# A change to a kernel

A Trainium2 kernel in raw Bass. Each change is traced through the code before it is run; then its result is given, and at the end why.

## The inputs

From the reference program:

~~~python
kernel_name = 'mk_decoder_postln_d1_seqx_r4_4de6a4'
~~~

The reference program's inputs, by name, type and shape:

~~~text
x: float32 [4, 512, 512]
itok_BxS_13_99985: int32 [4, 512]
ctx_2048: float32 [4, 512, 512]
L0_attn_Wq: float32 [512, 512]
L0_attn_Wk: float32 [512, 512]
L0_attn_Wv: float32 [512, 512]
L0_attn_Wo: float32 [512, 512]
L0_attn_Wg1: float32 [512, 32]
L0_attn_Wg2: float32 [32, 512]
L0_attn_norm_weight: float32 [512]
L0_ffn_gate_weight: float32 [128, 512]
L0_ffn_gate_up_proj: float32 [48, 384, 512]
L0_ffn_down_proj: float32 [48, 512, 192]
L0_ffn_old_to_new: int32 [128]
~~~

## The kernel

This version passes the check below. Parts that the changes do not touch are left out, as marked.

~~~python
from contextlib import ExitStack
import numpy as np
import concourse.bass as bass
from concourse import mybir
F32 = mybir.dt.float32
F32R = mybir.dt.float32r
BF16 = mybir.dt.bfloat16
F16 = mybir.dt.float16
I32 = mybir.dt.int32
U32 = mybir.dt.uint32
ALU = mybir.AluOpType
ACT = mybir.ActivationFunctionType
AX = mybir.AxisListType
P = 128
D = 512
KC = D // P
# ... lines 17 to 20 left out
H, HD = 16, 32
G = D // P
HG = P // HD
RANK = 32
LN_EPS, RMS_EPS = 1e-5, 1e-6
# ... lines 26 to 30 left out
OLD, E2, TOPK = 128, 48, 8
HALF_D = D // 2
FI = 192
CAP = 192
HALF = CAP // 2
NA, NBB = 12, 16
GE = 8
# ... lines 38 to 43 left out
NEG = -1e30
TAKEN = -3e38
ATTN_PACK = [("eye", P, (P,)), ("cos", P, (CH, HD)), ("sin", P, (CH, HD)), ("dk", P, (H,)), ("lam", P, (G,)), ("nw", P, (KC,)),
             ("dq", P, (G, P)), ("block", P, (P,)), ("wg1", P, (KC, RANK))]
SORT_PACK = [("before", P, (P,)), ("ids", P, (NT,)), ("tile_no", P, (SLOT_T,)), ("n_iota", P, (E2,)),
             ("ab_iota", P, (NA + NBB,)), ("place_no", GE * NA, (NBB,)), ("diag8", GE * NA, (GE,))]
# ... lines 50 to 52 left out
    for name, rows, shape in parts:
# ... lines 54 to 57 left out
def shape_constants():
# ... lines 59 to 62 left out
    decay = np.where(diff[:, None, :] >= 0, np.exp(lam[None, :, None] * np.maximum(diff, 0)[:, None, :]), 0).astype(f)
# ... lines 64 to 88 left out
def build(nc, d):
    with ExitStack() as ctx:
        def sb(name, shape, dt=F32):
            return ctx.enter_context(nc.sbuf_tensor(name, shape, dt))
        def sem(name):
            return ctx.enter_context(nc.semaphore(name))
        def sem2(name):
            return [sem(name + "_even"), sem(name + "_odd")]
# ... lines 97 to 109 left out
        def whole(t):
            return t[(slice(None),) * len(t.shape)]
        arena = sb("arena", [P, ARENA])
        cut = [0]
        def take(name, shape, dt=F32):
            words = int(np.prod(shape[1:])) * mybir.dt.size(dt) // 4
            at, cut[0] = cut[0], cut[0] + (words + 7) // 8 * 8
            assert cut[0] <= ARENA, (name, cut[0])
            part = arena[0:shape[0], at:at + words]
            if dt != F32:
                part = part.bitcast(dt)
            axes = "abcd"[:len(shape) - 1]
            if len(axes) == 1:
                return part
            return part.rearrange(f"p ({' '.join(axes)}) -> p {' '.join(axes)}", **dict(zip(axes[1:], shape[2:])))
# ... lines 125 to 128 left out
        token_of_place_d = nc.dram_tensor("token_of_place", (E2 * CAP, 1), I32, kind="Internal").ap()
        eye, cos, sin, dk, lam, nw, dq, block_diag, wg1 = unpack("attn_pack", ATTN_PACK)
        before, ids, tile_no, n_iota, ab_iota, place_no, diag8 = unpack("sort_pack", SORT_PACK)
        raw = sb("raw", [P, 4, KC, D])
        w_hi = sb("w_hi", [P, 4, KC, D], F32R)
        w_lo = sb("w_lo", [P, 4, KC, D], F32R)
        x_hi = sb("x_hi", [P, KC, P], F32R); x_lo = sb("x_lo", [P, KC, P], F32R)
        o_hi = sb("o_hi", [P, KC, P], F32R); o_lo = sb("o_lo", [P, KC, P], F32R)
        wg2 = sb("wg2", [RANK, D])
        gatew = sb("gatew", [OLD, D])
        o2n_i = sb("o2n_i", [OLD, 1], I32)
        ones = sb("ones", [P, P])
        zero = sb("zero", [P, D])
        minus_half = sb("minus_half", [P, H])
        warm = sb("warm", [P, H])
        decay = take("decay", [P, H, P])
        xT = take("xT", [P, 2, KC, P])
        x_res = sb("x_res", [P, 2, D])
        q_act = take("q_act", [P, D]); k_act = take("k_act", [P, D])
# ... lines 148 to 161 stand in the diff
        gated = take("gated", [P, D])
        squares = take("squares", [P, D])
        ms = take("ms", [P, H]); ms_eps = take("ms_eps", [P, H]); rms_inv = take("rms_inv", [P, H])
# ... lines 165 to 190 left out
        slot_token = sb("slot_token", [P, SLOT_T], I32)
# ... lines 192 to 198 stand in the diff
        stat2 = take("stat2", [P, 6]); mv2 = take("mv2", [P, 2]); ve2 = take("ve2", [P, 1]); rstd2 = take("rstd2", [P, 1])
        x2o = take("x2o", [P, 4, ROW])
        x2T = take("x2T", [P, KC, P])
        router = sb("router", [P, KC, E2])
        o2n_f = sb("o2n_f", [OLD, 1])
        pick = sb("pick", [OLD, E2])
        kept_bias = sb("kept_bias", [P, E2])
        logits = take("logits", [P, E2])
        top8 = take("top8", [P, TOPK])
# ... lines 208 to 214 stand in the diff
        before_b = sb("before_b", [P, P], BF16)
# ... lines 216 to 240 left out
        wdn_hi = [w_hi[:, k, 0:2, :] for k in range(2)]
        wdn_lo = [w_hi[:, k, 2:4, :] for k in range(2)]
        by_parity = lambda z: z[:, :, :].rearrange("p k t -> p (k t)")[:, 0:2 * CAP].rearrange("p (a s) -> p a s", a=2)
        ha_hi, ha_lo, hc, hc_hi = by_parity(x_hi), by_parity(x_lo), by_parity(o_hi), by_parity(o_lo)
        place_token = take("place_token", [HALF, E2, 2], I32)
        cidx_g = take("cidx_g", [HALF, 2, 2], I32)
        cidx_s = take("cidx_s", [HALF, 2, 2], I32)
# ... lines 248 to 254 stand in the diff
        ye = take("ye", [HALF, 2, 2, D])
        cut[0] = 0
        y_all = take("y_all", [P, NT, D])
# ... lines 258 to 264 stand in the diff
        xT_in = sem2("xT_in")
        x_in = sem2("x_in")
        setup = sem("setup"); zeroed = sem("zeroed"); sort_v = sem("sort_v"); sort_p = sem("sort_p")
# ... lines 268 to 274 stand in the diff
        q_turned = sem("q_turned"); k_turned = sem("k_turned")
        qT_copied = sem("qT_copied"); qT_decayed = sem("qT_decayed"); kT_copied = sem("kT_copied")
        g1_made = sem("g1_made"); g1_copied = sem("g1_copied"); gate_made = sem("gate_made"); gate_sig = sem("gate_sig")
        scored = sem("scored"); masked = sem("masked")
        add_made = sem("add_made"); add_cut = sem("add_cut"); st_decayed = sem("st_decayed"); st_new = sem("st_new")
        o_made = sem("o_made"); o_gated = sem("o_gated"); squared = sem("squared"); ms_made = sem("ms_made")
        ms_plus = sem("ms_plus"); rms_made = sem("rms_made"); o_normed = sem("o_normed")
        o_turned = sem("o_turned"); oT_copied = sem("oT_copied"); wo_made = sem("wo_made")
# ... lines 283 to 289 stand in the diff
        x2_turned = sem("x2_turned"); x2T_copied = sem("x2T_copied"); lg_made = sem("lg_made")
        router_v = sem("router_v"); rstep = sem("weights_v"); w_inverted = sem("w_inverted"); es_made = sem("es_made"); routed = sem("routed"); x2_kept = sem2("x2_kept")
        pick_v = sem("pick_v"); wo_scaled = sem("wo_scaled")
        wnat_in = sem("wnat_in"); tab_v = sem("tab_v"); pos_made = sem("pos_made"); hot_made = sem("hot_made")
        tab_made = sem("tab_made"); tab_cut = sem("tab_cut"); places_kept = sem("places_kept")
        c_half = sem("c_half"); tstep = sem("place_v"); hot_parts = sem("hot_parts")
# ... lines 296 to 302 stand in the diff
        def tiles_of_a(eng, step):
# ... lines 304 to 318 left out
        def at_least(eng, s, n):
            if not (isinstance(n, int) and n <= 0):
                eng.wait_ge(s, n)
# ... lines 322 to 351 left out
        def _(sp):
            sp.dma_start(whole(packs["sort_pack"]), d["sort_pack"]).then_inc(sort_in, 16)
# ... lines 354 to 358 left out
            sp.dma_start(whole(packs["attn_pack"]), d["attn_pack"]).then_inc(attn_in, 16)
            sp.dma_start(gatew[:, :], d["gate_weight"]).then_inc(gate_in, 16)
# ... lines 361 to 364 left out
            sp.dma_start(whole(decay), d["decay"]).then_inc(late_in, 16)
            sp.dma_start(spare_i[:, :], d["spare"]).then_inc(late_in, 16)
            for c in range(2):
# ... lines 368 to 374 stand in the diff
                    sp.dma_start(x1_d[r:r + P, :], zero[:, :]).then_inc(x1_kept[k], 16)
# ... lines 376 to 382 left out
            def a_tile(b, c, first, last):
                t = 4 * b + c
                if not first and not last:
                    bn, cn = next_of(b, c)
                    sp.wait_ge(g1_made, t)
                    sp.dma_start(xT[:, cn % 2], d["xT"][bass.ds(t + 1, 1)].rearrange("a p k t -> (a p) k t")).then_inc(xT_in[cn % 2], 16)
                if isinstance(t, int) and t == 1:
                    spare_rows()
                    sp.wait_ge(w_split, 4)
                    sp.dma_start(whole(raw), d["ctxw"]).then_inc(ctx_in, 16)
# ... lines 393 to 420 left out
            def keep_places(g):
                rows = token_of_place_d[bass.ds(g * GE * CAP, GE * CAP), :]
                sp.wait_ge(tab_cut, g + 1)
                sp.dma_start(rows.rearrange("(r b) a -> r (b a)", b=NBB), tab_i[:, :]).then_inc(places_kept, 16)
# ... lines 425 to 445 left out
        def _(pe):
            def three_passes(out, a_hi, a_lo, b_hi, b_lo, low=None, between=None):
                for i, (lhs, rhs) in enumerate(((a_hi, b_hi), (a_hi, b_lo), (a_lo, b_hi))):
                    if low and i == 2:
                        pe.wait_ge(*low)
                    for k in range(KC):
                        m = pe.matmul(out, lhs[:, k, :], rhs[:, k, :], start=(i == 0 and k == 0), stop=(i == 2 and k == KC - 1))
# ... lines 453 to 469 stand in the diff
                at_least(pe, add_cut, 3 * b + c)
                pe.wait_ge(xT_in[c % 2], 16 * (2 * b + c // 2 + 1))
                for k in range(KC):
                    m = pe.matmul(ps[0:RANK, PM, 0:P], wg1[:, k, :], xT[:, c % 2, k, :], start=(k == 0), stop=(k == KC - 1))
                m.then_inc(g1_made, 1)
            def turn_o(b, c):
# ... lines 476 to 478 left out
                for k in range(KC):
                    m = pe.transpose(ps[:, PT, k * P:(k + 1) * P], normed[:, k * P:(k + 1) * P], eye[:, :])
                m.then_inc(o_turned, 1)
            def project_o(b, c, now, cuts, between=None):
# ... lines 483 to 485 left out
                pe.wait_ge(gate_sig, now + 1)
                pe.wait_ge(add_cut, cuts)
                at_least(pe, r1_made, t)
                three_passes(ps[:, PM, :], o_hi, o_lo, w_hi[:, 3], w_lo[:, 3], between=between).then_inc(wo_made, 1)
            def a_tile(b, c, first, last):
                t = 4 * b + c
                bn, cn = next_of(b, c)
                pe.wait_ge(q_rotated, t + 1)
# ... lines 494 to 498 left out
                if not last:
                    project_v(bn, cn)
                gate_low(b, c)
                if not last:
                    project_q(bn, cn)
                pe.wait_ge(k_rotated, t + 1)
                pe.wait_ge(qT_copied, t + 1)
                pe.wait_ge(qT_decayed, t + 1)
                for g in range(G):
                    m = pe.transpose(ps[:, PT, g * P:(g + 1) * P], k_rot[:, g * P:(g + 1) * P], eye[:, :])
                m.then_inc(k_turned, 1)
# ... lines 510 to 519 stand in the diff
                    pe.wait_ge(k_decayed, 3 * b + c + 1)
                    pe.wait_ge(v_copied, t + 1)
                    pe.wait_ge(gate_sig, t + 1)
                    for g in range(G):
                        m = pe.matmul(ps[:, PM, g * P:(g + 1) * P], k_dec[:, c % 2, g * P:(g + 1) * P],
                                      v[:, c % 2, g * P:(g + 1) * P], start=True, stop=True)
                    m.then_inc(add_made, 1)
                if not last:
                    project_k(bn, cn)
                pe.wait_ge(v_copied, t + 1)
                pe.wait_ge(masked, 4 * t + G)
# ... lines 531 to 554 left out
            pe.matmul(ps[:, PO, 0:E1 * NT], before, flat, start=True, stop=True)
            pe.matmul(ps[:, PO, 64:64 + E1 * NT], ones[:, :], flat, start=True, stop=True).then_inc(sort_p, 1)
# ... lines 557 to 559 left out
            project_q(0, 0)
# ... lines 561 to 568 stand in the diff
            pe.wait_ge(late_in, 48)
# ... lines 570 to 572 left out
            BT, BS, BH, BY, BX, BL = 0, 1, 3, 4, 6, 7
# ... lines 574 to 577 left out
            def turn_x(p, k, place):
# ... lines 579 to 582 left out
                m.then_inc(xg1_turned, 1)
            def up(j, p, k):
# ... lines 585 to 587 left out
                for half in range(2):
                    cols = slice(half * HALF_D, (half + 1) * HALF_D)
                    three_passes(ps[:, BS + half, 0:HALF_D], x_hi, x_lo, expert_part(w_hi, e)[:, :, cols], expert_part(w_lo, e)[:, :, cols],
                                 (xg1_copied, 2 * k + p + 1)).then_inc(s_made, 1)
            def turn_h(p, k, half):
                pe.wait_ge(h1_made, 2 * (2 * k + p) + half + 1)
# ... lines 594 to 656 left out
            CT, CG, CY = 0, 2, 4
# ... lines 658 to 665 left out
            def c_up(p, k):
# ... lines 667 to 673 left out
                m.then_inc(gu_made[p], 1)
            def c_down(p, k):
# ... lines 676 to 678 left out
                for h in range(2):
                    cols = slice(h * HALF, (h + 1) * HALF)
# ... lines 681 to 686 left out
            def c_expert(n, p, k, left):
                first, last = is_first(n), left == 0
                c_up(p, k)
                if not last:
# ... lines 691 to 697 left out
        def _(act):
            def copy_v(b, c):
                t = 4 * b + c
# ... lines 701 to 721 stand in the diff
                act.activation(g1T[:, :], ps[0:RANK, PM, 0:P], ACT.Copy).then_inc(g1_copied, 1)
                act.wait_ge(k_turned, t + 1)
# ... lines 724 to 738 stand in the diff
                    act.wait_ge(ctx_in, 16)
                    act.wait_ge(k_made, NT)
                    for e in range(E1 - 1):
                        high_ctx(e)
                act.wait_ge(o_gated, t + 1)
                act.activation(squares[:, :], gated[:, :], ACT.Square).then_inc(squared, 1)
            def high_x(b, c):
                t = 4 * b + c
                act.wait_ge(xT_in[c % 2], 16 * (2 * b + c // 2 + 1))
                at_least(act, k_made, t)
                act.activation(whole(x_hi), xT[:, c % 2], ACT.Copy).then_inc(x_high, 1)
            def high_w(n):
                act.activation(w_hi[:, n], raw[:, n], ACT.Copy).then_inc(w_high, 1)
# ... lines 752 to 758 stand in the diff
            act.wait_ge(wqk_in, 32)
# ... lines 760 to 771 stand in the diff
            act.activation(whole(o_hi), ps[:, PT, :].rearrange("p (k t) -> p k t", k=KC), ACT.Copy).then_inc(o_high, 1)
            act.wait_ge(wo_made, NT)
            high_ctx(E1 - 1)
            BT, BS, BH, BX = 0, 1, 3, 6
            def high_x1(p, k):
                act.wait_ge(xg1_turned, 2 * k + p + 1)
# ... lines 778 to 794 stand in the diff
                act.activation(whole(o_hi).rearrange("p k t -> p (k t)"), ps[:, BH, :], ACT.Copy).then_inc(o_high, 1)
# ... lines 796 to 809 left out
            CT, CG, CY = 0, 2, 4
            def copy_x(p, k):
                act.wait_ge(c_turned[p], k + 1)
                act.activation(xgT[:, p, 0:2, :], ps[:, CT, 0:2 * CAP].rearrange("p (q s) -> p q s", q=2), ACT.Copy)\
                   .then_inc(c_copied, 1)
            def scale_y(p, k):
# ... lines 816 to 818 left out
                act.activation(ye[:, p, 0, :], ps[0:HALF, CY, :], ACT.Copy, scale=w_col[:, p, 0:1]).then_inc(y_scaled[p], 1)
            def c_expert(n, p, k, left):
# ... lines 821 to 828 stand in the diff
                    scale_y(1 - p, k - (1 - p))
                act.wait_ge(dn_in[p], 32 * (k + 1))
                at_least(act, dn_made[p], k)
                act.activation(wdn_hi[p][:, 0, :], wdn[p][:, 0, :], ACT.Copy)
                act.activation(wdn_hi[p][0:P // 2, 1, :], wdn[p][P // 2:P, 1, :], ACT.Copy)
                act.activation(wdn_hi[p][P // 2:P, 1, :], wdn[p][P // 2:P, 1, :], ACT.Copy).then_inc(dn_high, 1)
                act.wait_ge(h_made, 2 * (2 * k + p + 1))
                act.activation(ha_hi[:, p, :], h_a[:, p, :], ACT.Copy)
                act.activation(hc[0:P // 2, p, :], h_c[P // 2:P, p, :], ACT.Copy)
                act.activation(hc_hi[P // 2:P, p, :], h_c[P // 2:P, p, :], ACT.Copy).then_inc(h_high, 1)
# ... lines 839 to 847 left out
        def _(dve):
            dve.memset(ones[:, :], 1.0).then_inc(setup, 1)
            dve.memset(zero[:, :], 0.0).then_inc(zeroed, 1)
# ... lines 851 to 873 left out
            dve.tensor_reduce(tiles[:, :], whole(lot), AX.X, ALU.add).then_inc(sort_v, 1)
            dve.tensor_tensor(whole(rank), whole(rank), whole(total), ALU.subtract).then_inc(sort_v, 1)
            dve.wait_ge(sort_v, 10)
            dve.tensor_tensor_scan(tiles_cum[:, :], ones[:, 0:E1], tiles[:, :], 0.0, ALU.mult, ALU.add).then_inc(sort_v, 1)
# ... lines 878 to 892 left out
            dve.tensor_reduce(dest[:, :], whole(rank).rearrange("p e j -> p j e"), AX.X, ALU.add).then_inc(sort_v, 1)
# ... lines 894 to 899 left out
            dve.scalar_tensor_tensor(dest_i[:, :], row_i[:, :], float(SLOT_T), slot_i[:, :], ALU.mult, ALU.add).then_inc(sort_v, 1)
            dve.tensor_copy(ids_i[:, :], ids[:, :]).then_inc(sort_v, 1)
            def pick_rows():
                dve.wait_ge(gate_in, 32)
                dve.tensor_copy(o2n_f[:, :], o2n_i[:, :]).then_inc(pick_v, 1)
                dve.wait_ge(pick_v, 1)
# ... lines 906 to 922 stand in the diff
                    s = sin[:, c, a * HD // 2:(a + 1) * HD // 2].unsqueeze(1).to_broadcast([P, H, HD // 2])
                    m = dve.tensor_tensor(rv[:, :, a, :], xv[:, :, 1 - a, :], s, ALU.mult)
                m.then_inc(second, 1)
            def rotated_sum(b, c, which):
                t = 4 * b + c
                r1_, r2_, out, one, two, done, turned = (
                    (rot1_q, rot2_q, q_rot, q_r1, q_r2, q_rotated, q_turned),
                    (rot1_k, rot2_k, k_rot, k_r1, k_r2, k_rotated, k_turned))[which]
# ... lines 931 to 935 left out
                dve.tensor_tensor(out[:, :], r1_[:, :], r2_[:, :], ALU.add).then_inc(done, 1)
            def norm_o(b, c):
# ... lines 938 to 940 left out
                dve.tensor_tensor(normed[:, :].rearrange("p (h i) -> p h i", h=H), gated[:, :].rearrange("p (h i) -> p h i", h=H),
                                  rms_inv[:, :].unsqueeze(2).to_broadcast([P, H, HD]), ALU.mult).then_inc(o_normed, 1)
# ... lines 943 to 947 left out
            def layer_norm1(b, c):
# ... lines 949 to 952 left out
                dve.tensor_tensor(r1[:, :], ps[:, PM, :], x_res[:, c % 2, :], ALU.add).then_inc(r1_made, 1)
# ... lines 954 to 964 left out
            def a_tile(b, c, first, last):
                t = 4 * b + c
                bn, cn = next_of(b, c)
                dve.wait_ge(qT_copied, t + 1)
                dve.tensor_tensor(whole(q_decT), ps[:, PT, :].rearrange("p (g t) -> p g t", g=G), dq, ALU.mult)\
                   .then_inc(qT_decayed, 1)
                if not (isinstance(t, int) and t < 2):
# ... lines 972 to 981 stand in the diff
                    n = 3 * b + c
                    dve.wait_ge(add_made, n + 1)
                    at_least(dve, st_new, n)
                    dve.tensor_tensor(whole(state_add), ps[:, PM, :].rearrange("p (g t) -> p g t", g=G),
                                      block_diag[:, :].unsqueeze(1).to_broadcast([P, G, P]), ALU.mult).then_inc(add_cut, 1)
                    dve.wait_ge(add_cut, n + 1)
                    at_least(dve, o_made, t)
                    if c:
                        dve.wait_ge(st_decayed, 2 * b + c)
                        dve.tensor_tensor(state[:, c % 2], whole(state_add), whole(state_dec), ALU.add).then_inc(st_new, 1)
# ... lines 992 to 1005 stand in the diff
                if last:
                    for e in range(E1 - 1):
                        low_ctx(e)
# ... lines 1009 to 1015 stand in the diff
                at_least(dve, rms_made, t)
                dve.tensor_reduce(ms[:, :], squares[:, :].rearrange("p (h i) -> p h i", h=H), AX.X, ALU.add).then_inc(ms_made, 1)
            def low_x(b, c):
                t = 4 * b + c
                dve.wait_ge(x_high, t + 1)
                dve.tensor_tensor(whole(x_lo), xT[:, c % 2], whole(x_hi).bitcast(F32), ALU.subtract).then_inc(x_split, 1)
            def low_part(n):
                return dve.tensor_tensor(w_lo[:, n], raw[:, n], w_hi[:, n].bitcast(F32), ALU.subtract)
# ... lines 1024 to 1027 left out
            for i, n in enumerate((2, 0, 1)):
                dve.wait_ge(w_high, i + 1)
# ... lines 1030 to 1038 stand in the diff
            dve.wait_ge(late_in, 48)
            tiles_of_a(dve, a_tile)
# ... lines 1041 to 1045 left out
            low_ctx(E1 - 1)
            BT, BS, BH, BY, BL = 0, 1, 3, 4, 7
# ... lines 1048 to 1055 stand in the diff
            def route(p, k):
                j = 2 * k + p
                v0 = 4 * j
                dve.wait_ge(lg_made, 2 * k + p + 1)
                dve.tensor_tensor(logits[:, :], ps[:, BL, 0:E2], kept_bias[:, :], ALU.add).then_inc(router_v, 1)
                dve.wait_ge(router_v, v0 + 1)
                settle(dve)
                dve.max(top8[:, :], logits[:, :]).then_inc(router_v, 1)
# ... lines 1064 to 1070 stand in the diff
                                  whole(o_hi).bitcast(F32).rearrange("p k t -> p (k t)"), ALU.subtract).then_inc(h1_copied, 1)
            def low_x1(p, k):
                dve.wait_ge(x_high, NT + 2 * k + p + 1)
                dve.tensor_tensor(whole(x_lo).rearrange("p k t -> p (k t)"), ps[:, BT, :],
                                  whole(x_hi).bitcast(F32).rearrange("p k t -> p (k t)"), ALU.subtract).then_inc(xg1_copied, 1)
            def route_weights(p, k, place):
                j = 2 * k + p
                v0 = 4 * j
# ... lines 1079 to 1094 stand in the diff
                   .then_inc(routed, 1)
            def b_tile(j, p, k, left, place):
# ... lines 1097 to 1105 left out
                dve.tensor_tensor(r2[:, :], ps[:, BY, :], x1g[:, place, :], ALU.add).then_inc(r2_made, 1)
# ... lines 1107 to 1208 left out
            CT, CG, CY = 0, 2, 4
            LO, HI = slice(0, P // 2), slice(P // 2, P)
            def copy_x(p, k):
                dve.wait_ge(c_turned[p], k + 1)
                dve.tensor_copy(xgT[:, p, 2:4, :], ps[:, CT + 1, 0:2 * CAP].rearrange("p (q s) -> p q s", q=2))\
# ... lines 1214 to 1218 left out
            def scale_y(p, k):
                dve.wait_ge(dn_made[p], k + 1)
                dve.wait_ge(w_copied[p], k + 1)
                at_least(dve, y_added[p], 32 * k)
# ... lines 1223 to 1232 stand in the diff
                dve.wait_ge(g_made, 2 * (2 * k + p) + 2)
                dve.tensor_tensor(h_c[HI, p, :], ps[HI, CG + 1, 0:CAP], g_c[HI, :], ALU.mult).then_inc(h_made, 1)
                if not last:
# ... lines 1236 to 1238 left out
                if not last:
# ... lines 1240 to 1242 left out
                dve.tensor_tensor(wdn_lo[p][LO, 1, :], wdn[p][HI, 1, :], wdn_hi[p][HI, 1, :].bitcast(F32), ALU.subtract)\
# ... lines 1244 to 1246 left out
                dve.tensor_tensor(hc[HI, p, :], h_c[HI, p, :], hc_hi[HI, p, :].bitcast(F32), ALU.subtract).then_inc(h_split, 1)
# ... lines 1248 to 1255 left out
            for q in range(LAST):
# ... lines 1257 to 1266 left out
                dve.tensor_scalar(ve3[:, LT * q:LT * (q + 1)], mv3[:, LT * q:LT * (q + 1), 1], LN_EPS, None, ALU.add).then_inc(ve_made, 1)
                if q:
                    shift_of(q - 1)
            shift_of(LAST - 1)
# ... lines 1271 to 1277 stand in the diff
                pool.wait_ge(silu_, t + 1)
                pool.tensor_tensor(r1_[:, :].rearrange("p (h i) -> p h i", h=H), x[:, :].rearrange("p (h i) -> p h i", h=H),
                                   cos[:, c, :].unsqueeze(1).to_broadcast([P, H, HD]), ALU.mult).then_inc(one, 1)
            def decay_k(b, c):
                pool.wait_ge(k_rotated, 4 * b + c + 1)
                at_least(pool, add_made, 3 * b + max(c - 1, 0))
                pool.tensor_tensor(k_dec[:, c % 2, :].rearrange("p (h i) -> p h i", h=H), k_rot[:, :].rearrange("p (h i) -> p h i", h=H),
                                   dk[:, :].unsqueeze(2).to_broadcast([P, H, HD]), ALU.mult).then_inc(k_decayed, 1)
            def rstd1_of(b, c):
# ... lines 1287 to 1289 left out
                pool.tensor_scalar(ve1[:, :], mv1[:, 1:2], 1.0, LN_EPS, ALU.mult, ALU.add).then_inc(ve_made, 1)
                pool.wait_ge(ve_made, t + 1)
                at_least(pool, x1_made, t)
                pool.tensor_tensor(rstd1[:, :], ve1[:, :], minus_half[:, 0:1], ALU.pow).then_inc(rstd_made, 1)
# ... lines 1294 to 1302 left out
            def a_tile(b, c, first, last):
                t = 4 * b + c
                bn, cn = next_of(b, c)
# ... lines 1306 to 1309 left out
                if not last:
                    cosines(bn, cn, 0)
                if not last:
                    name_slots(t + 1)
                if not last:
                    cosines(bn, cn, 1)
                    if cn < CH - 1:
                        decay_k(bn, cn)
                if not first:
# ... lines 1319 to 1325 stand in the diff
            pool.wait_ge(attn_in, 16)
# ... lines 1327 to 1419 left out
def kernel(**inputs):
# ... lines 1421 to 1424 left out
    def rows(w):
# ... lines 1426 to 1453 left out
~~~

## The check

Each version is built for the chip and then run in the instruction-level simulator with its race detector on. The run must end, and the outputs must be finite and agree with the reference within bounds. A version can fail by a data race, a semaphore race, a deadlock, NaN or inf, wrong values, a read of memory that it has not written, or a refusal by the build. The simulator fills memory that was never written with NaN and refuses most reads of bytes that still belong to an earlier tile. The race detector takes semaphore waits and drains, with what follows from them, as order. Queue order serves between TensorE's matmuls and transposes, except in the row-tile case below; on another engine it does not order a compute instruction's write after an earlier compute instruction's read, whatever the distance. It also counts as data races, when nothing orders them, two engines on one PSUM bank and 32-partition quadrant, reads included; two matmuls from different row tiles of one tiling mode into one bank and quadrant; and two Pool instructions in which different Q7 cores both read or both write the same 16 partitions, the cores being counted from each operand's start partition. A wait on an engine's compute instruction covers its earlier compute instructions. Most reads of SBUF or PSUM bytes last written under another tensor's name are refused, padding included.

## Change 1, to the kernel above

~~~diff
--- before.py
+++ after.py
@@ -148,14 +148,15 @@
         rot1_q = take("rot1_q", [P, D]); rot1_k = take("rot1_k", [P, D])
         rot2_q = take("rot2_q", [P, D]); rot2_k = take("rot2_k", [P, D])
         q_rot = take("q_rot", [P, D]); k_rot = take("k_rot", [P, D])
+        by_place = lambda z: z.rearrange("p (g j) t -> p j g t", j=HG)
         k_dec = take("k_dec", [P, 2, D])
         v = take("v", [P, 2, D])
-        q_blocks = take("q_blocks", [P, G, HG, P])
+        qT = take("qT", [P, G, P])
         q_decT = take("q_decT", [P, G, P])
         kT = take("kT", [P, G, P])
         weighted = take("weighted", [P, H, P])
         g1T = take("g1T", [RANK, P])
-        sig_gate = take("sig_gate", [P, D])
+        tanh_gate = take("tanh_gate", [P, D])
         state = take("state", [P, 2, G, P])
         state_dec = take("state_dec", [P, G, P])
         state_add = take("state_add", [P, G, P])
@@ -192,7 +193,6 @@
         idx_g = sb("idx_g", [P, 2], I32)
         idx_s = sb("idx_s", [P, 2], I32)
         x1g = take("x1g", [P, 4, D])
-        sig_s = take("sig_s", [P, D])
         s_act = take("s_act", [P, D])
         h1 = take("h1", [P, D])
         r2 = take("r2", [P, D])
@@ -208,7 +208,7 @@
         marked = take("marked", [P, E2])
         neg_max = take("neg_max", [P, 1])
         es = take("es", [P, E2]); es1 = take("es1", [P, E2]); es_inv = take("es_inv", [P, E2])
-        expo = take("expo", [P, E2])
+        expo = take("expo", [P, E2]); expo2 = take("expo2", [P, E2])
         chosen = take("chosen", [P, E2])
         w_sum = take("w_sum", [P, 1]); w_inv = take("w_inv", [P, 1])
         not_chosen = take("not_chosen", [P, E2])
@@ -248,7 +248,6 @@
         xg = take("xg", [HALF, 2, 2, ROW])
         xgT = take("xgT", [P, 2, KC, CAP])
         w_col = take("w_col", [HALF, 2, 2])
-        sig_a = take("sig_a", [P, CAP]); sig_c = take("sig_c", [P, CAP])
         g_a = take("g_a", [P, CAP]); g_c = take("g_c", [P, CAP])
         h_a = take("h_a", [P, 2, CAP])
         h_c = take("h_c", [P, 2, CAP])
@@ -258,7 +257,7 @@
         stat3 = sb("stat3", [P, NT, 6]); mv3 = sb("mv3", [P, NT, 2]); ve3 = sb("ve3", [P, NT]); rstd3 = sb("rstd3", [P, NT])
         shift3 = sb("shift3", [P, NT])
         ps = ctx.enter_context(nc.psum_tensor("ps", [P, 8, 512], F32))
-        PQ, PK, PV, PT, PS0, PO, PM = 0, 1, 2, 3, 4, 6, 7
+        PT, PX, PO, PM, PS = 0, 1, 2, 3, 4
         attn_in = sem("attn_in"); late_in = sem("late_in"); sort_in = sem("sort_in"); gate_in = sem("gate_in"); ctx_in = sem("ctx_in"); wqk_in = sem("wqk_in"); wv_in = sem("wv_in"); wo_in = sem("wo_in")
         w_high = sem("w_high"); w_split = sem("w_split"); x_high = sem("x_high"); x_split = sem("x_split")
         o_high = sem("o_high")
@@ -268,7 +267,7 @@
         slot_sorted = sem("slot_sorted"); slots_cleared = sem("slots_cleared"); slots_named = sem("slots_named"); name_set = sem("name_set")
         rows_cleared = sem("rows_cleared")
         v_made = sem("v_made"); q_made = sem("q_made"); k_made = sem("k_made")
-        v_copied = sem("v_copied"); q_sig = sem("q_sig"); k_sig = sem("k_sig")
+        v_copied = sem("v_copied")
         q_silu = sem("q_silu"); k_silu = sem("k_silu")
         q_r1 = sem("q_r1"); k_r1 = sem("k_r1"); q_r2 = sem("q_r2"); k_r2 = sem("k_r2")
         q_rotated = sem("q_rotated"); k_rotated = sem("k_rotated"); k_decayed = sem("k_decayed")
@@ -283,7 +282,7 @@
         r1_made = sem("r1_made"); stat_made = sem("stat_made"); mv_made = sem("mv_made")
         ve_made = sem("ve_made"); rstd_made = sem("rstd_made"); x1_made = sem("x1_made"); x1_kept = sem2("x1_kept")
         slot_token_in = sem("slot_token_in"); idx_g_set = sem("idx_g_set"); idx_s_set = sem("idx_s_set"); x1_got = sem2("x1_got")
-        xg1_turned = sem("xg1_turned"); xg1_copied = sem("xg1_copied"); s_made = sem("s_made"); s_sig = sem("s_sig")
+        xg1_turned = sem("xg1_turned"); xg1_copied = sem("xg1_copied"); s_made = sem("s_made")
         s_silu = sem("s_silu"); h1_made = sem("h1_made"); h1_turned = sem("h1_turned"); h1_copied = sem("h1_copied")
         y1_made = sem("y1_made"); r2_made = sem("r2_made")
         x2_made = sem("x2_made")
@@ -296,7 +295,7 @@
         tab_masked = sem("tab_masked"); tab_step = sem("tab_step"); passed = sem("passed")
         gu_in = sem2("gu_in"); dn_in = sem2("dn_in"); place_token_in = sem("place_token_in"); cg_set = sem("cg_set"); cs_set = sem("cs_set")
         got = sem2("got"); c_turned = sem2("c_turned"); c_copied = sem("c_copied"); w_copied = sem2("w_copied")
-        gu_made = sem2("gu_made"); c_sig = sem("c_sig"); g_made = sem("g_made"); h_made = sem("h_made")
+        gu_made = sem2("gu_made"); g_made = sem("g_made"); h_made = sem("h_made")
         dn_made = sem2("dn_made"); dn_split = sem2("dn_split"); dn_high = sem("dn_high"); h_high = sem("h_high"); h_split = sem("h_split"); y_scaled = sem2("y_scaled"); y_added = sem2("y_added"); y_seeded = sem2("y_seeded")
         y_in = [sem("y_in_" + str(q)) for q in range(4)]; shift_made = sem("shift_made")
         out_made = sem("out_made"); out_kept = sem("out_kept")
@@ -368,7 +367,7 @@
                 sp.dma_start(x_res[:, c, :], d["x"][c * P:(c + 1) * P, :]).then_inc(x_in[c % 2], 16)
             sp.wait_ge(late_in, 48)
             sp.dma_start(token_of_slot_d.rearrange("(p j) a -> p (j a)", p=P), spare_i[:, :]).then_inc(slots_cleared, 16)
-            sp.wait_ge(zeroed, 2)
+            sp.wait_ge(zeroed, 1)
             def spare_rows():
                 for k in range(2):
                     r = TOK + k * P
@@ -453,17 +452,17 @@
                         if between:
                             between(i * KC + k)
                 return m
-            def project(n, bank, made, done, b, c):
+            def project(n, made, read, times, b, c):
                 t = 4 * b + c
                 pe.wait_ge(x_split, t + 1)
-                at_least(pe, done, t)
-                three_passes(ps[:, bank, :], x_hi, x_lo, w_hi[:, n], w_lo[:, n]).then_inc(made, 1)
+                at_least(pe, read, times)
+                three_passes(ps[:, PX, :], x_hi, x_lo, w_hi[:, n], w_lo[:, n]).then_inc(made, 1)
             def project_q(b, c):
-                project(0, PQ, q_made, q_silu, b, c)
+                project(0, q_made, v_copied, 4 * b + c + 1, b, c)
             def project_k(b, c):
-                project(1, PK, k_made, k_silu, b, c)
+                project(1, k_made, q_silu, 4 * b + c + 1, b, c)
             def project_v(b, c):
-                project(2, PV, v_made, v_copied, b, c)
+                project(2, v_made, k_silu, 4 * b + c, b, c)
             def gate_low(b, c):
                 t = 4 * b + c
                 at_least(pe, r1_made, t - 1)
@@ -510,10 +509,12 @@
                 pe.wait_ge(g1_copied, t + 1)
                 pe.matmul(ps[:, PM, :], g1T[:, :], wg2[:, :], start=True, stop=True).then_inc(gate_made, 1)
                 pe.wait_ge(kT_copied, t + 1)
+                at_least(pe, masked, 4 * t)
                 for g in range(G):
-                    at_least(pe, masked, 4 * t + max(g - 1, 0))
-                    pe.matmul(ps[:, PS0 + g % 2, :], kT[:, g, :], q_blocks[:, g, :, :].rearrange("p a b -> p (a b)"),
-                              start=True, stop=True).then_inc(scored, 1)
+                    for j in range(HG):
+                        rows = slice(j * HD, (j + 1) * HD)
+                        m = pe.matmul(ps[:, PS + j, g * P:(g + 1) * P], kT[rows, g, :], qT[rows, g, :], start=True, stop=True)
+                m.then_inc(scored, 1)
                 if not first:
                     turn_o(*last_of(b, c))
                 if c < CH - 1:
@@ -561,8 +562,8 @@
             project_k(0, 0)
             pe.wait_ge(pick_v, 2)
             for k in range(KC):
-                pe.matmul(ps[:, PS0, k * E2:(k + 1) * E2], gatew[:, k * P:(k + 1) * P], pick[:, :], start=True, stop=True)
-            pe.matmul(ps[:, PS0, KC * E2:(KC + 1) * E2], ones[:, :], pick[:, :], start=True, stop=True).then_inc(sort_p, 1)
+                pe.matmul(ps[:, PS, k * E2:(k + 1) * E2], gatew[:, k * P:(k + 1) * P], pick[:, :], start=True, stop=True)
+            pe.matmul(ps[:, PS, KC * E2:(KC + 1) * E2], ones[:, :], pick[:, :], start=True, stop=True).then_inc(sort_p, 1)
             pe.wait_ge(pick_v, 4)
             pe.wait_ge(sort_v, 5)
             pe.wait_ge(attn_in, 16)
@@ -701,21 +702,18 @@
                 act.wait_ge(v_made, t + 1)
                 if not (isinstance(t, int) and t < 2):
                     act.wait_ge(o_made, t - 1)
-                act.activation(v[:, c % 2, :], ps[:, PV, :], ACT.Copy).then_inc(v_copied, 1)
-            def sigmoids(b, c, which):
-                t = 4 * b + c
-                bank, buf, made, done, free = ((PQ, q_act, q_made, q_sig, q_rotated), (PK, k_act, k_made, k_sig, k_rotated))[which]
+                act.activation(v[:, c % 2, :], ps[:, PX, :], ACT.Copy).then_inc(v_copied, 1)
+            def silus(b, c, which):
+                t = 4 * b + c
+                buf, made, done, free = ((q_act, q_made, q_silu, q_rotated), (k_act, k_made, k_silu, k_rotated))[which]
                 act.wait_ge(made, t + 1)
                 at_least(act, free, t)
-                act.activation(buf[:, :], ps[:, bank, :], ACT.Sigmoid).then_inc(done, 1)
+                act.activation(buf[:, :], ps[:, PX, :], ACT.Silu).then_inc(done, 1)
             def a_tile(b, c, first, last):
                 t = 4 * b + c
                 bn, cn = next_of(b, c)
                 act.wait_ge(q_turned, t + 1)
-                for j in range(HG):
-                    rows = slice(j * HD, (j + 1) * HD)
-                    m = act.activation(q_blocks[rows, :, j, :], ps[rows, PT, :].rearrange("p (g t) -> p g t", g=G), ACT.Copy)
-                m.then_inc(qT_copied, 1)
+                act.activation(whole(qT), ps[:, PT, :].rearrange("p (g t) -> p g t", g=G), ACT.Copy).then_inc(qT_copied, 1)
                 if not last:
                     copy_v(bn, cn)
                 act.wait_ge(g1_made, t + 1)
@@ -724,15 +722,15 @@
                 act.activation(whole(kT), ps[:, PT, :].rearrange("p (g t) -> p g t", g=G), ACT.Copy).then_inc(kT_copied, 1)
                 act.wait_ge(gate_made, t + 1)
                 at_least(act, o_gated, t)
-                act.activation(sig_gate[:, :], ps[:, PM, :], ACT.Sigmoid).then_inc(gate_sig, 1)
-                if not last:
-                    sigmoids(bn, cn, 0)
+                act.activation(tanh_gate[:, :], ps[:, PM, :], ACT.Tanh, scale=0.5).then_inc(gate_sig, 1)
+                if not last:
+                    silus(bn, cn, 0)
                 if not first:
                     act.wait_ge(o_turned, t)
                     at_least(act, wo_made, t - 1)
                     act.activation(whole(o_hi), ps[:, PT, :].rearrange("p (k t) -> p k t", k=KC), ACT.Copy).then_inc(o_high, 1)
                 if not last:
-                    sigmoids(bn, cn, 1)
+                    silus(bn, cn, 1)
                 if split_ahead(b, c):
                     high_x(*next_of(bn, cn))
                 if last:
@@ -752,7 +750,7 @@
             def high_ctx(e):
                 act.activation(w_hi[:, e], raw[:, e], ACT.Copy).then_inc(w_high, 1)
             act.wait_ge(setup, 2)
-            act.activation(warm[:, :], minus_half[:, :], ACT.Sigmoid)
+            act.activation(warm[:, :], minus_half[:, :], ACT.Silu)
             high_x(0, 0)
             act.wait_ge(wv_in, 16)
             high_w(2)
@@ -760,12 +758,11 @@
             high_w(0)
             high_w(1)
             copy_v(0, 0)
-            sigmoids(0, 0, 0)
-            sigmoids(0, 0, 1)
+            silus(0, 0, 0)
+            silus(0, 0, 1)
             high_x(0, 1)
             act.wait_ge(wo_scaled, 1)
             high_w(3)
-            act.wait_ge(zeroed, 2)
             tiles_of_a(act, a_tile)
             act.wait_ge(o_turned, NT)
             act.wait_ge(wo_made, NT - 1)
@@ -778,17 +775,17 @@
                 at_least(act, s_made, 2 * (2 * k + p))
                 act.activation(whole(x_hi).rearrange("p k t -> p (k t)"), ps[:, BT, :], ACT.Copy).then_inc(x_high, 1)
             def front(p, k):
-                at_least(act, s_silu, 2 * (2 * k + p))
+                at_least(act, h1_made, 2 * (2 * k + p))
                 for half in range(2):
                     cols = slice(half * HALF_D, (half + 1) * HALF_D)
                     act.wait_ge(s_made, 2 * (2 * k + p) + half + 1)
-                    act.activation(sig_s[:, cols], ps[:, BS + half, 0:HALF_D], ACT.Sigmoid).then_inc(s_sig, 1)
+                    act.activation(s_act[:, cols], ps[:, BS + half, 0:HALF_D], ACT.Silu).then_inc(s_silu, 1)
             def copy_x2(p, k):
                 act.wait_ge(x2_turned, 2 * k + p + 1)
                 act.activation(whole(x2T).rearrange("p k t -> p (k t)"), ps[:, BX, :], ACT.Copy).then_inc(x2T_copied, 1)
             def exps(p, k):
                 act.wait_ge(router_v, 4 * (2 * k + p) + 4)
-                act.activation(es[:, :], logits[:, :], ACT.Sigmoid, bias=neg_max[:, 0:1]).then_inc(es_made, 1)
+                act.activation(es[:, :], logits[:, :], ACT.Tanh, bias=neg_max[:, 0:1], scale=0.25).then_inc(es_made, 1)
             def b_tile(j, p, k, left, place):
                 act.wait_ge(h1_turned, 2 * k + p + 1)
                 at_least(act, y1_made, 2 * k + p)
@@ -821,8 +818,8 @@
                 first, last = is_first(n), left == 0
                 act.wait_ge(gu_made[p], k + 1)
                 at_least(act, h_made, 2 * (2 * k + p))
-                act.activation(sig_a[:, :], ps[:, CG, 0:CAP], ACT.Sigmoid)
-                act.activation(sig_c[0:P // 2, :], ps[0:P // 2, CG + 1, 0:CAP], ACT.Sigmoid).then_inc(c_sig, 1)
+                act.activation(g_a[:, :], ps[:, CG, 0:CAP], ACT.Silu).then_inc(g_made, 1)
+                act.activation(g_c[P // 2:P, :], ps[0:P // 2, CG + 1, 0:CAP], ACT.Silu).then_inc(g_made, 1)
                 if not last:
                     copy_x(1 - p, k + p)
                 if not first:
@@ -906,17 +903,15 @@
                 dve.tensor_scalar(pick[:, :], n_iota[:, :], o2n_f[:, 0:1], None, ALU.is_equal).then_inc(pick_v, 1)
             def keep_router():
                 dve.wait_ge(sort_p, 2)
-                dve.tensor_copy(whole(router).rearrange("p k n -> p (k n)"), ps[:, PS0, 0:KC * E2]).then_inc(pick_v, 1)
-                dve.tensor_scalar(kept_bias[:, :], ps[:, PS0, KC * E2:(KC + 1) * E2], -1.0, -NEG, ALU.add, ALU.mult).then_inc(pick_v, 1)
-            def silu(b, c, which):
-                t = 4 * b + c
-                bank, x, r2_, sig, done, second, rotated = (
-                    (PQ, q_act, rot2_q, q_sig, q_silu, q_r2, q_rotated),
-                    (PK, k_act, rot2_k, k_sig, k_silu, k_r2, k_rotated))[which]
-                dve.wait_ge(sig, t + 1)
+                dve.tensor_copy(whole(router).rearrange("p k n -> p (k n)"), ps[:, PS, 0:KC * E2]).then_inc(pick_v, 1)
+                dve.tensor_scalar(kept_bias[:, :], ps[:, PS, KC * E2:(KC + 1) * E2], -1.0, -NEG, ALU.add, ALU.mult).then_inc(pick_v, 1)
+            def sines(b, c, which):
+                t = 4 * b + c
+                x, r2_, done, second, rotated = (
+                    (q_act, rot2_q, q_silu, q_r2, q_rotated),
+                    (k_act, rot2_k, k_silu, k_r2, k_rotated))[which]
+                dve.wait_ge(done, t + 1)
                 at_least(dve, rotated, t)
-                dve.tensor_tensor(x[:, :], ps[:, bank, :], x[:, :], ALU.mult).then_inc(done, 1)
-                dve.wait_ge(done, t + 1)
                 xv = x[:, :].rearrange("p (h a i) -> p h a i", a=2, i=HD // 2)
                 rv = r2_[:, :].rearrange("p (h a i) -> p h a i", a=2, i=HD // 2)
                 for a in range(2):
@@ -972,10 +967,10 @@
                     finish_x1(*last_of(*last_of(b, c)))
                 if not first:
                     norm_o(*last_of(b, c))
-                for g in range(G):
-                    dve.wait_ge(scored, 4 * t + g + 1)
-                    dve.tensor_tensor(weighted[:, g * HG:(g + 1) * HG, :], ps[:, PS0 + g % 2, :].rearrange("p (h t) -> p h t", h=HG),
-                                      decay[:, g * HG:(g + 1) * HG, :], ALU.mult).then_inc(masked, 1)
+                dve.wait_ge(scored, t + 1)
+                for j in range(HG):
+                    dve.tensor_tensor(by_place(weighted)[:, j], ps[:, PS + j, :].rearrange("p (g t) -> p g t", g=G), by_place(decay)[:, j],
+                                      ALU.mult).then_inc(masked, 1)
                 if not first:
                     copy_o(*last_of(b, c))
                 if c < CH - 1:
@@ -992,14 +987,14 @@
                     else:
                         dve.tensor_copy(state[:, c % 2], whole(state_add)).then_inc(st_new, 1)
                 if not last:
-                    silu(bn, cn, 0)
+                    sines(bn, cn, 0)
                 if first:
                     dve.wait_ge(w_high, 4)
                     low_part(3).then_inc(w_split, 1)
                 if not last:
                     rotated_sum(bn, cn, 0)
                 if not last:
-                    silu(bn, cn, 1)
+                    sines(bn, cn, 1)
                     rotated_sum(bn, cn, 1)
                 if split_ahead(b, c):
                     low_x(*next_of(bn, cn))
@@ -1009,7 +1004,7 @@
                 dve.wait_ge(o_made, t + 1)
                 dve.wait_ge(gate_sig, t + 1)
                 at_least(dve, o_normed, t)
-                dve.tensor_tensor(gated[:, :], ps[:, PO, :], sig_gate[:, :], ALU.mult).then_inc(o_gated, 1)
+                dve.scalar_tensor_tensor(gated[:, :], tanh_gate[:, :], 1.0, ps[:, PO, :], ALU.add, ALU.mult).then_inc(o_gated, 1)
                 if not first:
                     layer_norm1(*last_of(b, c))
                 dve.wait_ge(squared, t + 1)
@@ -1030,9 +1025,9 @@
                 low_part(n).then_inc(w_split, 1)
             pick_rows()
             dve.wait_ge(attn_in, 16)
-            silu(0, 0, 0)
+            sines(0, 0, 0)
             rotated_sum(0, 0, 0)
-            silu(0, 0, 1)
+            sines(0, 0, 1)
             rotated_sum(0, 0, 1)
             keep_router()
             low_x(0, 1)
@@ -1048,8 +1043,6 @@
             def hidden(p, k, half):
                 n = 2 * (2 * k + p) + half
                 cols = slice(half * HALF_D, (half + 1) * HALF_D)
-                dve.wait_ge(s_sig, n + 1)
-                dve.tensor_tensor(s_act[:, cols], ps[:, BS + half, 0:HALF_D], sig_s[:, cols], ALU.mult).then_inc(s_silu, 1)
                 dve.wait_ge(s_silu, n + 1)
                 at_least(dve, h1_turned, 2 * k + p)
                 dve.tensor_tensor(h1[:, cols], ps[:, BS + half, 0:HALF_D], s_act[:, cols], ALU.mult).then_inc(h1_made, 1)
@@ -1064,7 +1057,7 @@
                 dve.wait_ge(router_v, v0 + 2)
                 settle(dve)
                 dve.match_replace(marked[:, :], top8[:, :], logits[:, :], TAKEN).then_inc(router_v, 1)
-                dve.tensor_scalar(neg_max[:, :], top8[:, 0:1], -1.0, None, ALU.mult).then_inc(router_v, 1)
+                dve.tensor_scalar(neg_max[:, :], top8[:, 0:1], -0.25, None, ALU.mult).then_inc(router_v, 1)
             def low_h(p, k):
                 dve.wait_ge(o_high, NT + 2 * k + p + 1)
                 dve.tensor_tensor(whole(o_lo).rearrange("p k t -> p (k t)"), ps[:, BH, :],
@@ -1079,16 +1072,18 @@
                 dve.wait_ge(router_v, v0 + 4)
                 dve.tensor_scalar(not_chosen[:, :], marked[:, :], TAKEN / 2, -1.0, ALU.is_le, ALU.add).then_inc(rstep, 1)
                 dve.wait_ge(es_made, 2 * k + p + 1)
-                r0 = 5 * j
+                r0 = 6 * j
                 dve.tensor_scalar(es1[:, :], es[:, :], -1.0, 1.0, ALU.mult, ALU.add).then_inc(rstep, 1)
                 dve.wait_ge(rstep, r0 + 2)
                 dve.reciprocal(es_inv[:, :], es1[:, :]).then_inc(rstep, 1)
                 dve.wait_ge(rstep, r0 + 3)
-                dve.tensor_tensor(expo[:, :], es[:, :], es_inv[:, :], ALU.mult).then_inc(rstep, 1)
+                dve.scalar_tensor_tensor(expo[:, :], es[:, :], 1.0, es_inv[:, :], ALU.add, ALU.mult).then_inc(rstep, 1)
                 dve.wait_ge(rstep, r0 + 4)
-                dve.scalar_tensor_tensor(chosen[:, :], marked[:, :], TAKEN / 2, expo[:, :], ALU.is_le, ALU.mult,
+                dve.tensor_tensor(expo2[:, :], expo[:, :], expo[:, :], ALU.mult).then_inc(rstep, 1)
+                dve.wait_ge(rstep, r0 + 5)
+                dve.scalar_tensor_tensor(chosen[:, :], marked[:, :], TAKEN / 2, expo2[:, :], ALU.is_le, ALU.mult,
                                          accum_out=w_sum[:, :]).then_inc(rstep, 1)
-                dve.wait_ge(rstep, r0 + 5)
+                dve.wait_ge(rstep, r0 + 6)
                 dve.reciprocal(w_inv[:, :], w_sum[:, :]).then_inc(w_inverted, 1)
                 dve.wait_ge(w_inverted, j + 1)
                 dve.scalar_tensor_tensor(x2o[:, place, D:ROW], chosen[:, :], w_inv[:, 0:1], not_chosen[:, :], ALU.mult, ALU.add)\
@@ -1223,10 +1218,6 @@
                 dve.tensor_scalar(ye[:, p, 1, :], ps[0:HALF, CY + 1, :], w_col[:, p, 1:2], None, ALU.mult).then_inc(y_scaled[p], 1)
             def c_expert(n, p, k, left):
                 first, last = is_first(n), left == 0
-                dve.wait_ge(c_sig, 2 * k + p + 1)
-                at_least(dve, h_made, 2 * (2 * k + p))
-                dve.tensor_tensor(g_a[:, :], ps[:, CG, 0:CAP], sig_a[:, :], ALU.mult).then_inc(g_made, 1)
-                dve.tensor_tensor(g_c[HI, :], ps[LO, CG + 1, 0:CAP], sig_c[LO, :], ALU.mult).then_inc(g_made, 1)
                 dve.wait_ge(g_made, 2 * (2 * k + p) + 1)
                 at_least(dve, dn_made[p], k)
                 dve.tensor_tensor(h_a[:, p, :], ps[:, CG, CAP:2 * CAP], g_a[:, :], ALU.mult).then_inc(h_made, 1)
@@ -1271,7 +1262,6 @@
         @block.gpsimd
         def _(pool):
             pool.memset(minus_half[:, :], -0.5).then_inc(setup, 1)
-            pool.memset(whole(q_blocks), 0.0).then_inc(zeroed, 1)
             def cosines(b, c, which):
                 t = 4 * b + c
                 x, r1_, silu_, one = ((q_act, rot1_q, q_silu, q_r1), (k_act, rot1_k, k_silu, k_r1))[which]
@@ -1319,7 +1309,7 @@
                     rstd1_of(*last_of(b, c))
                 pool.wait_ge(ms_made, t + 1)
                 settle(pool)
-                pool.tensor_scalar(ms_eps[:, :], ms[:, :], 1.0 / HD, RMS_EPS, ALU.mult, ALU.add).then_inc(ms_plus, 1)
+                pool.tensor_scalar(ms_eps[:, :], ms[:, :], 1.0 / HD, 4 * RMS_EPS, ALU.mult, ALU.add).then_inc(ms_plus, 1)
                 pool.wait_ge(ms_plus, t + 1)
                 at_least(pool, o_normed, t)
                 pool.tensor_tensor(rms_inv[:, :], ms_eps[:, :], minus_half[:, :], ALU.pow).then_inc(rms_made, 1)
~~~

### Trace

1. The diff in order:
   - Buffers: `by_place` added; `q_blocks` becomes `qT`; `sig_gate` becomes `tanh_gate`; `sig_s`, `sig_a`, `sig_c` go; `expo2` is added.
   - Banks: PT, PX, PO, PM, PS = 0, 1, 2, 3, 4.
   - Semaphores `q_sig`, `k_sig`, `s_sig`, `c_sig` go; the `zeroed` wait drops to 1.
   - PE: `project` uses one bank PX; scores are 16 matmuls of 32 rows into PS+j with one `scored`; router pick moves to PS.
   - ACT: Silu straight to `q_act`, `k_act`, `s_act`, `g_a`, `g_c`; Tanh for the gate and `es`.
   - DVE: `sines`, four masks by j, `gated` as (tanh+1)*o, `hidden` shortened, `neg_max` factor -0.25, `rstep` six per tile, `g_made` increments leave.
   - Pool: memset goes; epsilon becomes `4 * RMS_EPS`.

2. Do the three projections overwrite PX before it is read? `project_v` waits `k_silu` >= t, `project_q` waits `v_copied` >= t+1, `project_k` waits `q_silu` >= t+1. All three readers are ACT instructions reading `ps[:, PX, :]`, and each increments after its read. At t=0, v waits 0, q waits 1, k waits 1; at t=5 they are 5, 6, 6. DVE no longer reads these banks. Every overwrite is ordered.

3. Can those tighter waits form a cycle? PE in tile t: q transposes, `project_v(next)`, `gate_low`, `project_q(next)`, k transposes, gate, scores, `turn_o`, add, `project_k(next)`. ACT: `qT`, `copy_v(next)`, `g1T`, `kT`, tanh, `silus` q, `o_hi`, `silus` k. `project_q` needs `copy_v(next)`, which needs `v_made` and `o_made` >= t, both earlier on PE. `project_k` needs `silus` q, behind tanh; tanh needs `gate_made`, earlier on PE, and `o_gated` >= t, from DVE's previous tile. Before the first tile, ACT goes `copy_v`, q, k, matching the waits. `o_hi` needs `turn_o`, which precedes `project_k`. DVE's masks precede its `sines`. No cycle appears. The call of `project_v(0, 0)` is in left-out lines.

4. Score matmuls: g=0, j=0..3 use rows 0-31, 32-63, 64-95, 96-127 and write banks 4, 5, 6, 7, columns 0-127; g=3 writes columns 384-511 of the same banks. Do different row tiles meet in one bank? The bank index is j, the row tile index, so no. The Trainium skill allows row starts 0/32/64/96 and says matmuls complete in program order, so the last one's increment covers all sixteen. Each has `start=True` and nothing accumulates, so bit clearing over the bank does no harm.

5. Head mapping: old output g held j blocks, head 4g+j. New bank PS+j, block g is head 4g+j; `by_place(weighted)[:, j]` picks (g, j) for all g, and `decay` likewise. Shapes [P, 4, 128] agree. `masked` rises by HG=4 per tile; PE waits 4t before scoring and `4 * t + G` before use. `scored` is waited at t+1 with one increment per tile.

6. Is `qT` overwritten while old scores read it? ACT waits `q_turned` t+1, a PE instruction after the previous tile's scores; a wait covers earlier ones. The same wait protects `weighted` through `scored`. DVE reads PT for `q_decT` only after `qT_copied`, so that read and ACT's `qT` copy do not meet there. `qT` is fully written, so the lost memset leaves no unwritten bytes; the printed waits on its second `zeroed` count both changed.

7. Renumbered banks at start and end. Router pick writes bank 4; the printed `pe.wait_ge(pick_v, 4)` follows both DVE reads before scoring. At the phase B border: bank 0 was PT, whose last ACT read is `o_hi`, followed by DVE's low part, and the last output projection consumes both. Bank 1 was read last by Silu k. Bank 2 was PO, read for `gated` before that projection. Bank 3 was PM, read for `r1`; BH is written after `h1_made`, later on DVE than `r1`. Banks 4-7 were read by masks much earlier. These borders hold.

8. Gate arithmetic: tanh(z/2)+1 = 2*sigmoid(z), so `gated` doubles, the mean square is four times as large, and `4 * RMS_EPS` makes the normalised result equal. `scalar_tensor_tensor` has one SBUF and one PSUM tensor input, which is legal. `tanh_gate` is overwritten after `o_gated` >= t.

9. Router arithmetic: t = tanh((l-max)/4), with bias -0.25*max and scale 0.25. (1+t)/(1-t) = e^{x/2}, and its square is e^x. At the maximum it is 1; at -1e30, t=-1, giving 0/2=0, no NaN. Precision loss for small weights is negligible after normalising.

10. `rstep`: not_chosen 1, es1 2, es_inv 3, expo 4, expo2 5, chosen 6, so r0 = 6j fits; waits are r0+2 to r0+6. `expo2` at j+1 follows a wait of r0+4, covering the previous `chosen` read. Any other waiters on this semaphore are not printed.

11. `hidden`: ACT waits `h1_made` 2j before rewriting `s_act`; DVE reads the bank after `s_silu` n+1. ACT may then read BS+1 while DVE reads BS: different banks. ACT's tile waits `h1_turned` j+1, and DVE's halves precede that, so no cycle.

12. Phase C: could ACT's second Silu collide with DVE's `h_a`? `h_a` reads bank CG; the Silu reads CG+1, rows 0-63. `h_c` reads CG+1 after `g_made` +2. `g_a` and `g_c` rewrites wait `h_made` 2(2k+p). The partition shift 0-63 to 64-127 starts on quadrant boundaries.

13. Arena: phase A falls by 1536 words and none of the others grows, so space holds. Offsets of B buffers move; their first writes hang on gathers of x1 after phase A. Reset lines and some table buffers are left out, a residual doubt.

14. The riskiest new access is the four row tiles writing concurrently, closed by `ps[:, PS + j, ...]`; next is shared PX, closed by `at_least(pe, read, times)`. No fault was found in the printed lines. The forecast is a pass.

Verdict before the run: it passes the check (chance of passing: 84 in 100).

### Result

The version passed the check. It also gave the right result on a Trainium2 chip.

## Why change 1 passed

A near version failed with a data race:

~~~text
PsumBankConflict: PSUM bank conflict (core 0): DVE READ(ps) and the earlier PE WRITE(ps) both use PSUM bank 4, partitions 0-31, and nothing orders them: the earlier instruction is PE instruction #93 and engine DVE is only synchronized with PE instructions through #84.
Prior Instruction I-588 :  PE Matmult out=[dt.float32@ps_set+2432:[[4096, 128], [1, 128]]] in=[dt.float32@arena_set+9600:[[19200, 32], [1, 128]], dt.float32@arena_set+10624:[[19200, 32], [1, 128]]] start_tensor_calc=True stop_tensor_calc=True tile_size=(32, 128) tile_position=(0, 0) 
[cut]
~~~

From that version to this one:

~~~diff
--- before.py
+++ after.py
@@ -149,4 +149,5 @@
         rot2_q = take("rot2_q", [P, D]); rot2_k = take("rot2_k", [P, D])
         q_rot = take("q_rot", [P, D]); k_rot = take("k_rot", [P, D])
+        by_place = lambda z: z.rearrange("p (g j) t -> p j g t", j=HG)
         k_dec = take("k_dec", [P, 2, D])
         v = take("v", [P, 2, D])
@@ -514,5 +515,5 @@
                         rows = slice(j * HD, (j + 1) * HD)
                         m = pe.matmul(ps[:, PS + j, g * P:(g + 1) * P], kT[rows, g, :], qT[rows, g, :], start=True, stop=True)
-                    m.then_inc(scored, 1)
+                m.then_inc(scored, 1)
                 if not first:
                     turn_o(*last_of(b, c))
@@ -967,8 +968,8 @@
                 if not first:
                     norm_o(*last_of(b, c))
-                for g in range(G):
-                    dve.wait_ge(scored, 4 * t + g + 1)
-                    dve.tensor_tensor(weighted[:, g * HG:(g + 1) * HG, :], ps[:, PS:PS + HG, g * P:(g + 1) * P],
-                                      decay[:, g * HG:(g + 1) * HG, :], ALU.mult).then_inc(masked, 1)
+                dve.wait_ge(scored, t + 1)
+                for j in range(HG):
+                    dve.tensor_tensor(by_place(weighted)[:, j], ps[:, PS + j, :].rearrange("p (g t) -> p g t", g=G), by_place(decay)[:, j],
+                                      ALU.mult).then_inc(masked, 1)
                 if not first:
                     copy_o(*last_of(b, c))
~~~

The easiest place to break is the handover of the score banks. Head j of every group g now goes to `ps[:, PS + j, g * P:(g + 1) * P]`, so each of banks 4 to 7 is written in all four trips of g. DVE may read a bank only after that bank's last write, in the trip g = 3. `m.then_inc(scored, 1)` after both loops and `dve.wait_ge(scored, t + 1)` ensure that. `by_place` then lets each mask read one whole bank.

The near version incremented inside the g loop and waited `4 * t + g + 1`. Its first mask read all four banks at columns 0-127 after four matmuls. The message fits: DVE is synchronised through #84, while #93 writes offset 2432 = 4 * 512 + 384, which is g = 3, j = 0, bank 4. Counting back four matmuls per g, #84 is the last of g = 0, so the reader is likely the first mask.

The columns are disjoint. The deciding rule, in the message, the stated check and the Trainium skill's PSUM page, goes by bank and quadrant. That page says such a collision raises an error and spoils data; no chip run of the near version is shown.

The row-tile rule is met separately: `PS + j` gives each row tile its own bank.

The trace in hindsight. Steps 4 and 5 decided it: one increment covers all sixteen matmuls, `scored` is waited at t+1, and PE waits for `masked` at 4t before rewriting. Step 14 ranked the row tiles first, whereas the near version's run shows the DVE read against later PE writes in the same bank to be the tight place; steps 4 and 5 close it without naming that bank conflict. Steps 3 and 6 place the q transposes, whose lines are left out; step 7 rests partly on unprinted phase B order. Steps 3, 10 and 13 state their unprinted lines. The pass settles for the simulator the `project_v(0, 0)` call, any other `rstep` waiters and the arena doubt; the chip run shows a right result.

To carry over. When a change spreads a group's matmul outputs over several PSUM banks, list for each bank every write still to come when the reader's wait is met: disjoint columns do not separate two engines in one bank and quadrant. Also check that different row tiles of one tiling mode, when nothing orders them, keep to different banks or quadrants.
